# A change to a kernel

A Trainium2 kernel in raw Bass. Each change is traced through the code before it is run; then its result is given, and at the end why.

## The inputs

The reference program's inputs, by name, type and shape:

~~~text
x: float32 [8, 256, 512]
ctx_2048: float32 [8, 256, 512]
g_xattn: float32 [2]
g_ffn: float32 [2]
L0_xattn_time_decay: float32 [512]
L0_xattn_time_first: float32 [512]
L0_ffn_w1: float32 [2048, 512]
L0_ffn_w2: float32 [512, 2048]
L1_xattn_Wq: float32 [512, 512]
L1_xattn_bq: float32 [512]
L1_xattn_Wkv: float32 [512, 1024]
L1_xattn_bkv: float32 [1024]
L1_xattn_Wp: float32 [512, 512]
L1_xattn_bp: float32 [512]
L1_ffn_w1: float32 [1408, 512]
L1_ffn_w2: float32 [1408, 512]
L1_ffn_w3: float32 [512, 1408]
~~~

## The kernel

This version passes the check below. Parts that the changes do not touch are left out, as marked.

~~~python
from contextlib import ExitStack
import numpy as np
import concourse.bass as bass
from concourse import mybir
F32 = mybir.dt.float32
F16 = mybir.dt.float16
BF16 = mybir.dt.bfloat16
U8 = mybir.dt.uint8
U32 = mybir.dt.uint32
ALU = mybir.AluOpType
ACT = mybir.ActivationFunctionType
AX = mybir.AxisListType
P = 128
B, S, D = 8, 256, 512
N = B * S
NT = N // P
DC = D // P
TB = S // P
HID0 = 2048
HID1 = 1408
SLICES = 3 * D // P
HEADS = 16
HD = D // HEADS
LN_EPS = 1e-5
ROUND = 1.5 * 2.0 ** 23
LOW = 2.0 ** -11
GRP = 4
def live(n):
    return not isinstance(n, int) or 0 <= n < NT
def later(n, k):
    return not isinstance(n, int) or n >= k
def over_tiles(eng, body):
    for n in range(GRP):
        body(n, n)
    with eng.Fori(1, NT // GRP) as it:
        for j in range(GRP):
            body(it * GRP + j, j)
    for n in range(NT, NT + GRP):
        body(n, n % GRP)
class Tensors:
    def __init__(self, nc, ctx, prefix):
        self.nc, self.ctx, self.prefix, self.semaphores = nc, ctx, prefix, []
    def sb(self, name, shape, dt=F32):
        return self.ctx.enter_context(self.nc.sbuf_tensor(self.prefix + name, shape, dt))
    def ps(self, name, shape, dt=F32):
        return self.ctx.enter_context(self.nc.psum_tensor(self.prefix + name, shape, dt))
    def sem(self, name):
        s = self.ctx.enter_context(self.nc.semaphore(self.prefix + name))
        self.semaphores.append(s)
        return s
    def block(self):
        self.ctx.callback(self.clear)
        return self.ctx.enter_context(self.nc.Block())
    def clear(self):
        for s in self.semaphores:
            self.nc.gpsimd.sem_clear(s)
        self.nc.all_engine_barrier()
def column(t, i):
    return t[:, bass.ds(i, 1)]
def row_tile(t, n):
    return t[:, bass.ds(n, 1), :].rearrange("p a d -> p (a d)")
# ... lines 62 to 68 left out
        block = t.block()
        x_rows = x
        @block.sync
        def _(sp):
            for k in range(4):
                sp.dma_start(g.X[:, 4 * k:4 * k + 4, :], x_rows[:, 4 * k:4 * k + 4, :]).then_inc(x_in[k], 16)
            sp.dma_start(gates[:, 0:2], g_xattn.rearrange("(a n) -> a n", a=1).broadcast_to([P, 2])).then_inc(g_in, 16)
            sp.dma_start(gates[:, 2:4], g_ffn.rearrange("(a n) -> a n", a=1).broadcast_to([P, 2])).then_inc(g_in, 16)
        @block.gpsimd
        def _(pool):
            pool.memset(g.ident[:], 0.0).then_inc(zeroed, 1)
            pool.memset(g.ones[:], 1.0)
            pool.memset(g.minus_round[:], -ROUND).then_inc(made, 1)
            pool.wait_ge(zeroed, 1)
            pool.affine_select(out=g.ident[:], in_=g.ident[:], compare_op=ALU.not_equal, fill=1.0, base=0,
                               pattern=[[-1, P]], channel_multiplier=1).then_inc(made, 1)
            pool.wait_ge(made, 2)
        @block.scalar
        def _(act):
            act.wait_ge(g_in, 32)
            nc.scalar.activation(g.gate[:], gates[:], ACT.Tanh).then_inc(tanh_done, 1)
            act.wait_ge(tanh_done, 1)
        @block.vector
        def _(dve):
            for n in range(NT):
                if n % 4 == 0:
                    dve.wait_ge(x_in[n // 4], 16)
                last = nc.vector.bn_stats(g.stats[:, n, :], g.X[:, n, :])
            last.then_inc(stats, 1)
            dve.wait_ge(stats, 1)
# ... lines 99 to 101 left out
    mean, diff, var, root, inv, fix = (tmp[:, k, :] for k in range(6))
# ... lines 103 to 130 left out
def wkv_mixer(nc, g, ctx_cols, time_decay, time_first, w1, w2):
# ... lines 132 to 137 left out
    with ExitStack() as ctx:
# ... lines 139 to 158 left out
        raw_in = [t.sem(f"raw_in{k}") for k in range(2)]
# ... lines 160 to 166 left out
        ln_vector, ln_scalar, ln_ready = norm_factors(nc, g, t)
        block = t.block()
# ... lines 169 to 179 left out
        def _(sp):
            sp.dma_start(raw[:, 0, :], time_decay).then_inc(u_in, 16)
            sp.dma_start(raw[:, 1, :], time_first).then_inc(u_in, 16)
            def body(b, j):
                if in_range(b):
                    if later(b, 2):
                        sp.wait_ge(ev_ready, b * 2 - 2)
                    sp.dma_start(C[:, j], ctx_cols[:, :, bass.ds(b * S, S)]).then_inc(c_in[j], 16)
                if isinstance(b, int) and b == 1:
                    for k, w in enumerate((w1, w2)):
                        sp.dma_start(rawW[:, k, :], w.rearrange("p c n -> p (c n)")).then_inc(raw_in[k], 16)
            over_batches(sp, body)
# ... lines 192 to 212 left out
        def _(act):
# ... lines 214 to 228 left out
            def rounding(lo, width, done):
                for k in range(2):
                    ins = nc.scalar.activation(rawW[:, k, bass.ds(lo, width)], rawW[:, k, bass.ds(lo, width)], ACT.Copy,
                                               bias=ROUND, scale=small[:, 1, k:k + 1])
                ins.then_inc(shifted, 1)
                act.wait_ge(shifted, done + 1)
                for k in range(2):
                    ins = nc.scalar.activation(g.W0[:, k, bass.ds(lo, width)], rawW[:, k, bass.ds(lo, width)], ACT.Sign,
                                               bias=g.minus_round[:])
                ins.then_inc(signed, 1)
            def body(b, j):
                if in_range(b):
                    if later(b, 2):
                        act.wait_ge(turned, b * 2 - 2)
                    for k in range(TB):
                        n = b * TB + k
                        ins = nc.scalar.activation(EK[:, j, k, :], row_tile(g.X, n), ACT.Exp,
                                                   bias=column(g.shift, n), scale=column(g.rstd, n))
# ... lines 247 to 281 left out
        def _(pe):
# ... lines 283 to 311 left out
        def _(dve):
# ... lines 313 to 324 left out
            def body(b, j):
# ... lines 326 to 333 left out
                for half in range(2):
# ... lines 335 to 348 left out
                    if half == 0 and in_range(b - 2):
                        m = b - 2
                        dve.wait_ge(y_turned, m * 2 + 2)
                        for k in range(TB):
                            xt = row_tile(g.X, m * TB + k)
# ... lines 354 to 356 left out
                    if in_range(b - 1):
# ... lines 358 to 361 left out
                        nc.vector.scalar_tensor_tensor(out=ND[:, q, 1], in0=ND[:, q, 1], scalar=2.0, in1=R[:, half],
                                                       op0=ALU.subtract, op1=ALU.mult).then_inc(rest, 1)
# ... lines 364 to 377 left out
def bit_ffn(nc, g, w12, w3, w_scratch):
    HC = HID0 // P
    with ExitStack() as ctx:
# ... lines 381 to 383 left out
        XN = t.sb("XN", [P, 2, D])
        XQ = t.sb("XQ", [P, 2, D], F16)
        XT = t.sb("XT", [P, 2, DC, P], F16)
# ... lines 387 to 390 left out
        pH = t.ps("pH", [P, HID0])
        pO = t.ps("pO", [P, 2, D])
        xn, xmax, xstep, xinv, xshift, xq = (t.sem(k) for k in ("xn", "xmax", "xstep", "xinv", "xshift", "xq"))
# ... lines 394 to 398 left out
        waited = t.sem("waited")
# ... lines 400 to 403 left out
        pSize = t.ps("pSize", [P, SLICES])
        raw_in = [t.sem(f"raw_in{k}") for k in range(SLICES)]
        tern_out = [t.sem(f"tern_out{k}") for k in range(2)]
        sized, size_added, winv_step, winv_ready, wshifted, signed = (
            t.sem(k) for k in ("sized", "size_added", "winv_step", "winv", "wshifted", "signed"))
        waited_weights = t.sem("waited_weights")
        ln_vector, ln_scalar, ln_ready = norm_factors(nc, g, t)
        block = t.block()
# ... lines 412 to 417 stand in the diff
            with pool.Fori(0, SLICES // 2) as it:
                for i in range(2):
                    pool.wait_ge(signed, it * 2 + i + 1)
                    pool.dma_start(w_scratch[:, bass.ds(it * 2 + i, 1), :].rearrange("p a n -> p (a n)"),
                                   tern[:, i, :]).then_inc(tern_out[i], 16)
            for i in range(2):
                pool.wait_ge(tern_out[i], SLICES // 2 * 16)
        @block.sync
        def _(sp):
            def hold(semaphore, value):
                sp.wait_ge(semaphore, value)
                sp.sem_inc(waited, 1)
            def body(n, j):
                if live(n):
                    hold(xq, n + 1)
                    if later(n, 2):
                        hold(h_summed, n - 1)
                    sp.dma_start_transpose(XT[:, j % 2], XQ[:, j % 2]).then_inc(xt_in[j % 2], 16)
                if live(n - 1):
                    m, i = n - 1, (j - 1) % 2
                    hold(hq, m + 1)
                    if later(m, 2):
                        hold(o_summed, m - 1)
                    sp.dma_start_transpose(HT[:, i], HQ[:, i]).then_inc(ht_in[i], 16)
            over_tiles(sp, body)
        @block.tensor
        def _(pe):
            def body(n, j):
# ... lines 446 to 464 left out
                if isinstance(n, int) and n == GRP - 1:
                    pe.wait_ge(sized, SLICES)
                    nc.tensor.matmul(pSize[:], g.ones[:], sizes[:], start=True, stop=True).then_inc(size_added, 1)
            over_tiles(pe, body)
        @block.scalar
        def _(act):
            ln_scalar(act)
            def round_slice(k, j):
                if j == 0:
                    act.wait_ge(winv_ready, 1)
                whole = raw[:, bass.ds(k, 1), :].rearrange("p a n -> p (a n)")
                nc.scalar.activation(whole, whole, ACT.Copy, bias=ROUND, scale=column(winv, k)).then_inc(wshifted, 1)
# ... lines 477 to 479 left out
                act.sem_inc(waited_weights, 1)
                nc.scalar.activation(tern[:, j % 2, :], whole, ACT.Sign, bias=g.minus_round[:]).then_inc(signed, 1)
            def body(n, j):
                if live(n - 1):
                    m, r, i = n - 1, (j - 1) % GRP, (j - 1) % 2
                    act.wait_ge(h_summed, m + 1)
                    if later(m, 2):
                        act.wait_ge(hq, m - 1)
                    nc.scalar.activation(H[:, i, :], pH[:], ACT.Gelu, scale=small[:, r, 0, 3:4]).then_inc(gelu_done, 1)
                if isinstance(n, int) and n < GRP:
                    for k in range(n * SLICES // GRP, (n + 1) * SLICES // GRP):
                        act.wait_ge(raw_in[k], 16)
# ... lines 492 to 498 stand in the diff
                    if later(m, 2):
                        act.wait_ge(ht_in[i], (m - i) * 8)
                    nc.scalar.activation(HQ[:, i, :], H[:, i, :], ACT.Copy, bias=-ROUND).then_inc(hq, 1)
            over_tiles(act, body)
        @block.vector
        def _(dve):
            ln_vector(dve)
            dve.wait_ge(ln_ready, 1)
            nc.vector.tensor_tensor(out_gain[:], g.wmean[:, 1:2], g.gate[:, 2:3], ALU.mult).then_inc(gain_ready, 1)
            dve.wait_ge(gain_ready, 1)
            def row_factors(n, which, r, top, step, inv, gain):
                size, unit, back, factor = (small[:, r, which, k:k + 1] for k in range(4))
# ... lines 511 to 513 left out
                nc.vector.reciprocal(back, unit).then_inc(inv, 1)
                nc.vector.tensor_scalar(factor, unit, gain, None, ALU.mult).then_inc(step, 1)
                dve.wait_ge(inv, n + 1)
                return back
# ... lines 518 to 537 left out
            def body(n, j):
                if live(n - 4):
                    m = n - 4
                    xt = row_tile(g.X, m)
                    dve.wait_ge(o_summed, m + 1)
                    nc.vector.scalar_tensor_tensor(out=xt, in0=pO[:, j % 2, :], scalar=small[:, j, 1, 3:4], in1=xt,
                                                   op0=ALU.mult, op1=ALU.add).then_inc(x_done, 1)
                if live(n):
# ... lines 546 to 548 left out
                    nc.vector.tensor_scalar(XN[:, i, :], row_tile(g.X, n), column(g.rstd, n), column(g.shift, n),
                                            ALU.mult, ALU.add).then_inc(xn, 1)
                    dve.wait_ge(xn, n + 1)
                    if later(n, 4):
                        dve.wait_ge(gelu_done, n - 3)
                    nc.vector.tensor_reduce(small[:, j, 0, 0:1], XN[:, i, :], AX.X, ALU.max,
                                            apply_absolute_value=True).then_inc(xmax, 1)
                    back = row_factors(n, 0, j, xmax, xstep, xinv, g.wmean[:, 0:1])
                    nc.vector.tensor_scalar(XN[:, i, :], XN[:, i, :], back, ROUND, ALU.mult, ALU.add).then_inc(xshift, 1)
# ... lines 558 to 560 left out
                    nc.vector.tensor_scalar(XQ[:, i, :], XN[:, i, :], -ROUND, None, ALU.add).then_inc(xq, 1)
                if live(n - 4):
                    m = n - 4
                    dve.wait_ge(x_done, m + 1)
                    nc.vector.bn_stats(g.stats[:, bass.ds(m, 1), :].rearrange("p a s -> p (a s)"),
                                       row_tile(g.X, m)).then_inc(stats, 1)
                if live(n - 1):
                    m, r, i = n - 1, (j - 1) % GRP, (j - 1) % 2
                    dve.wait_ge(gelu_done, m + 1)
                    nc.vector.tensor_reduce(small[:, r, 1, 0:1], H[:, i, :], AX.X, ALU.max,
                                            apply_absolute_value=True).then_inc(hmax, 1)
                    back = row_factors(m, 1, r, hmax, hstep, hinv, out_gain[:])
                    nc.vector.tensor_scalar(H[:, i, :], H[:, i, :], back, ROUND, ALU.mult, ALU.add).then_inc(hshift, 1)
                if isinstance(n, int) and n == GRP - 1:
                    slice_factors()
            over_tiles(dve, body)
            dve.wait_ge(stats, NT)
# ... lines 578 to 635 stand in the diff
            def body(n, j):
                if live(n):
# ... lines 638 to 725 stand in the diff
                    if later(m, 2):
                        act.wait_ge(kt_in[i], (m - i) * 8)
# ... lines 728 to 740 stand in the diff
                    m, i = n - 1, (j - 1) % 2
                    pool.wait_ge(kp0, m + 1)
                    if later(m, 1):
                        pool.wait_ge(kp2, m)
                    nc.gpsimd.tensor_tensor(by_head(KR[:]), by_head(KI[:]), KP[:, i, :, 0, :],
                                            ALU.subtract).then_inc(kr1, 1)
                    pool.wait_ge(kp1, m + 1)
                    nc.gpsimd.tensor_tensor(KP[:, i, :, 2, :], by_head(KR[:]), KP[:, i, :, 1, :],
                                            ALU.subtract).then_inc(kp2, 1)
# ... lines 750 to 775 stand in the diff
                    dve.wait_ge(kmax, n + 1)
                    nc.vector.tensor_scalar(ks[:, 1, :], ks[:, 0, :], 1.0 / 127, 1e-8, ALU.mult, ALU.max).then_inc(kunit, 1)
                    dve.wait_ge(kunit, n + 1)
                    nc.vector.reciprocal(ks[:, 2, :], ks[:, 1, :]).then_inc(kinv, 1)
                    dve.wait_ge(kinv, n + 1)
# ... lines 781 to 803 stand in the diff
                    ins.then_inc(qunit, 1)
                    dve.wait_ge(qunit, m + 1)
                    nc.vector.reciprocal(qs[:, 1, :], qs[:, 3, :]).then_inc(qinv, 1)
                    dve.wait_ge(qinv, m + 1)
                    nc.vector.tensor_scalar(qs[:, 2, :], qs[:, 1, :], QSCALE, None, ALU.mult).then_inc(qback, 1)
                    dve.wait_ge(qback, m + 1)
                    nc.vector.tensor_tensor(by_head(QF[:]), by_head(QF[:]), spread(qs[:, 2, :]), ALU.mult).then_inc(qq, 1)
# ... lines 811 to 844 stand in the diff
LAG = 6
def attention(nc, g, Wp, bp, q_scratch, w_scratch):
    with ExitStack() as ctx:
        t = Tensors(nc, ctx, "at_")
        RING = 4
        wp = t.sb("wp", [P, DC, D])
        bpg, LN = t.sb("bpg", [P, D]), t.sb("LN", [P, 1])
        QT = t.sb("QT", [P, HEADS, P], BF16)
        SS = t.sb("SS", [P, RING, KEYS])
        E = t.sb("E", [P, RING, KEYS], F16)
        ET = t.sb("ET", [P, RING, NT, P], F16)
        top = t.sb("top", [P, HEADS, 2])
        nbias = t.sb("nbias", [P, HEADS, 2])
        total, inv = t.sb("total", [P, HEADS]), t.sb("inv", [P, HEADS])
        NQS = t.sb("NQS", [P, NT, HEADS])
# ... lines 860 to 862 left out
        pS = t.ps("pS", [P, 2, HALF])
        pO = t.ps("pO", [P, 2, 512])
        pT = t.ps("pT", [P, DC, P])
        pP = t.ps("pP", [P, D])
        qt_in = [t.sem(f"qt_in{k}") for k in range(4)]
        et_in = [t.sem(f"et_in{k}") for k in range(RING)]
        w_in, waited, made, nqs, next_in = (t.sem(k) for k in ("w_in", "waited", "made", "nqs", "next_in"))
# ... lines 870 to 873 left out
        block = t.block()
# ... lines 875 to 888 left out
        def _(sp):
            sp.dma_start(wp[:], Wp).then_inc(w_in, 16)
            sp.dma_start(bpg[:], bp.rearrange("(a n) -> a n", a=1).broadcast_to([P, D])).then_inc(w_in, 16)
            def hold(semaphore, value):
                sp.wait_ge(semaphore, value)
                sp.sem_inc(waited, 1)
            def load_queries(q, k):
                if later(q, 1):
                    hold(scored, 2 * unit(q - 1, 4 * k + 3) + 2)
                sp.dma_start(QT[:, 4 * k:4 * k + 4, :],
                             q_scratch[bass.ds(q, 1), :, 4 * k * P:(4 * k + 4) * P]
                             .rearrange("a p (h r) -> p (a h) r", h=4)).then_inc(qt_in[k], 16)
            for k in range(4):
                load_queries(0, k)
            def body(q, h):
                if h % 4 == 0 and isinstance(q, int) and q == 0 and h:
                    load_queries(1, h // 4 - 1)
                if h % 4 == 0 and not isinstance(q, int):
                    load_queries(q + (1 if h else 0), h // 4 - 1 if h else 3)
                if live(q):
                    u = unit(q, h)
                    hold(exped, u + 1)
                    if later(q, 1) or h >= RING:
                        hold(weighed, u - RING + 1)
                    sp.dma_start_transpose(ET[:, h % RING], E[:, h % RING]).then_inc(et_in[h % RING], 16)
# ... lines 914 to 925 left out
        def _(pe):
# ... lines 927 to 982 left out
        def _(dve):
# ... lines 984 to 986 left out
            def body(q, h):
                before = behind(q, h, 1)
# ... lines 989 to 1016 left out
                if h == LAG + 4 + DC and live(done):
                    xt = row_tile(g.X, done)
# ... lines 1019 to 1029 left out
        def _(pool):
# ... lines 1031 to 1035 left out
            def body(q, h):
                if live(q):
                    u = unit(q, h)
                    pool.wait_ge(scaled, u + 1)
                    unit_of = NQS[:, bass.ds(q, 1), h:h + 1].rearrange("p a h -> p (a h)")
                    nc.gpsimd.tensor_tensor(nbias[:, h, 1:2], nbias[:, h, 0:1], unit_of, ALU.mult).then_inc(biased, 1)
                    pool.wait_ge(biased, 2 * u + 1)
                    nc.gpsimd.tensor_tensor(nbias[:, h, 1:2], nbias[:, h, 1:2], LN[:], ALU.add).then_inc(biased, 1)
                    if h == 0:
                        xt = row_tile(g.X, q)
                        nc.gpsimd.tensor_tensor(xt, xt, bpg[:], ALU.add).then_inc(x_biased, 1)
            over_row_tiles(pool, body)
        @block.scalar
        def _(act):
            act.wait_ge(made, 2)
            def body(q, h):
                if live(q):
# ... lines 1053 to 1058 left out
                    nc.scalar.activation(E[:, h % RING].bitcast(U8)[:, 0:2 * KEYS:2], SS[:, h % RING, :], ACT.Exp,
                                         bias=nbias[:, h, 1:2],
# ... lines 1061 to 1070 left out
def gated_ffn(nc, g, out):
    HC = HID1 // P
    with ExitStack() as ctx:
# ... lines 1074 to 1079 left out
        XN, XR = t.sb("XN", [P, D]), t.sb("XR", [P, D])
        XP = t.sb("XP", [P, 2, 2, D], F16)
        XT = t.sb("XT", [P, 2, 2 * DC, P], F16)
# ... lines 1083 to 1087 left out
        xn, xhigh, xrest, xlow, g_summed, sg, hf, hhigh, hrest, hlow, o_summed, x_done = (
            t.sem(k) for k in ("xn", "xhigh", "xrest", "xlow", "g_summed", "sg", "hf", "hhigh", "hrest", "hlow",
                               "o_summed", "x_done"))
# ... lines 1091 to 1093 left out
        waited, wl_ready = t.sem("waited"), t.sem("wl_ready")
        ln_vector, ln_scalar, ln_ready = norm_factors(nc, g, t)
        block = t.block()
        @block.sync
        def _(sp):
            def hold(semaphore, value):
                sp.wait_ge(semaphore, value)
                sp.sem_inc(waited, 1)
            def body(n, j):
                if live(n):
                    hold(xlow, n + 1)
                    if later(n, 2):
                        hold(g_summed, n - 1)
                    sp.dma_start_transpose(XT[:, j % 2], XP[:, j % 2].rearrange("p a d -> p (a d)")).then_inc(xt_in[j % 2], 16)
                if live(n - 1):
                    m, i = n - 1, (j - 1) % 2
                    hold(hlow, m + 1)
                    if later(m, 2):
                        hold(o_summed, m - 1)
                    sp.dma_start_transpose(HT[:, i], HP[:, i].rearrange("p a d -> p (a d)")).then_inc(ht_in[i], 16)
                if live(n - 4):
                    m, i = n - 4, j % 2
                    hold(x_done, m + 1)
                    sp.dma_start(out[:, bass.ds(m, 1), :].rearrange("p a d -> p (a d)"), row_tile(g.X, m)).then_inc(stored[i], 16)
            over_tiles(sp, body)
            for i in range(2):
                sp.wait_ge(stored[i], NT // 2 * 16)
        @block.tensor
        def _(pe):
            def body(n, j):
                if live(n - 1):
                    m, i = n - 1, (j - 1) % 2
                    pe.wait_ge(xt_in[i], (m - i) * 8 + 16)
                    for which in range(2):
                        if later(m, 1):
                            pe.wait_ge((sg, hf)[which], m)
                        for lo in range(0, HID1, 512):
                            width = min(512, HID1 - lo)
# ... lines 1132 to 1153 left out
        def _(act):
# ... lines 1155 to 1178 left out
        def _(dve):
# ... lines 1180 to 1191 left out
            def body(n, j):
# ... lines 1193 to 1197 left out
                if live(n - 1):
# ... lines 1199 to 1207 left out
                    nc.vector.tensor_tensor(HR[:], HF[:], HP[:, i, 0, :], ALU.subtract).then_inc(hrest, 1)
                if live(n - 3):
                    m, i = n - 3, (j - 3) % 2
                    xt = row_tile(g.X, m)
                    dve.wait_ge(o_summed, m + 1)
                    nc.vector.scalar_tensor_tensor(out=xt, in0=pO[:, i, :], scalar=g.gate[:, 3:4], in1=xt,
                                                   op0=ALU.mult, op1=ALU.add).then_inc(x_done, 1)
            over_tiles(dve, body)
def store(nc, g, out):
    with ExitStack() as ctx:
        t = Tensors(nc, ctx, "out_")
        stored = t.sem("stored")
        block = t.block()
        rows = out
        @block.sync
        def _(sp):
            for k in range(4):
                sp.dma_start(rows[:, 4 * k:4 * k + 4, :], g.X[:, 4 * k:4 * k + 4, :]).then_inc(stored, 16)
            sp.wait_ge(stored, 64)
class Shared:
    pass
def layout(i):
    rows = lambda a: np.ascontiguousarray(a.reshape(-1, P, a.shape[-1]).transpose(1, 0, 2))
    both = np.concatenate([i["L1_ffn_w1"], i["L1_ffn_w2"]], axis=0)
    return {
        "x": rows(i["x"]), "ctx_cols": rows(i["ctx_2048"].reshape(N, D).T),
        "g_xattn": i["g_xattn"], "g_ffn": i["g_ffn"],
        "time_decay": np.ascontiguousarray(i["L0_xattn_time_decay"].reshape(DC, P).T),
        "time_first": np.ascontiguousarray(i["L0_xattn_time_first"].reshape(DC, P).T),
        "w1_0": rows(i["L0_ffn_w1"].T), "w2_0": rows(i["L0_ffn_w2"].T),
        "Wq": rows(i["L1_xattn_Wq"]), "bq": i["L1_xattn_bq"], "Wkv": rows(i["L1_xattn_Wkv"]),
        "bkv": i["L1_xattn_bkv"], "Wp": rows(i["L1_xattn_Wp"]), "bp": i["L1_xattn_bp"],
        "w12_1": rows(both.T), "w3_1": rows(i["L1_ffn_w3"].T),
    }
def build(nc, a, out, stage=4):
    with ExitStack() as ctx:
        t = Tensors(nc, ctx, "")
        g = Shared()
        g.X = t.sb("X", [P, NT, D])
        g.stats = t.sb("stats", [P, NT, 6])
        g.rstd, g.shift = t.sb("rstd", [P, NT]), t.sb("shift", [P, NT])
        g.gate = t.sb("gate", [P, 4])
        g.ident, g.ones = t.sb("ident", [P, P]), t.sb("ones", [P, P])
# ... lines 1251 to 1257 stand in the diff
            wkv_mixer(nc, g, a["ctx_cols"], a["time_decay"], a["time_first"], a["w1_0"], a["w2_0"])
            if stage >= 2:
                bit_ffn(nc, g, a["w12_1"], a["w3_1"], w_scratch)
        if stage >= 3:
            g.KT = t.sb("KT", [P, HEADS, N], BF16)
            g.W1 = g.KT[:].rearrange("p h n -> p (h n)").bitcast(F16)
            with ExitStack() as inner:
# ... lines 1265 to 1271 stand in the diff
        else:
            store(nc, g, out)
def kernel(**inputs):
    from concourse import bacc
    from concourse.bass_utils import run_bass_kernel_spmd
    nc = bacc.Bacc("TRN2", target_bir_lowering=False, num_devices=1)
    arrays = {f"in_{k}": v for k, v in layout({k: np.asarray(v) for k, v in inputs.items()}).items()}
    handles = {k[3:]: nc.dram_tensor(k, v.shape, mybir.dt.from_np(v.dtype), kind="ExternalInput").ap()
               for k, v in arrays.items()}
    out = nc.dram_tensor("out_x", (P, NT, D), F32, kind="ExternalOutput").ap()
# ... lines 1282 to 1284 left out
~~~

## The check

Each version is built for the chip and then run in the instruction-level simulator with its race detector on. The run must end, and the outputs must be finite and agree with the reference within bounds. A version can fail by a data race, a semaphore race, a deadlock, NaN or inf, wrong values, a read of memory that it has not written, or a refusal by the build. The simulator fills memory that was never written with NaN and refuses most reads of bytes that still belong to an earlier tile.

## Change 1, to the kernel above

~~~diff
--- before.py
+++ after.py
@@ -412,6 +412,8 @@
         @block.gpsimd
         def _(pool):
             for k in range(SLICES):
+                if k >= 2:
+                    pool.wait_ge(raw_in[k - 2], 16)
                 source = w12[:, k // 2, k % 2 * HID1:(k % 2 + 1) * HID1] if k < 2 * DC else (
                     w3.rearrange("p c n -> p (c n)")[:, (k - 2 * DC) * HID1:(k - 2 * DC + 1) * HID1])
                 pool.dma_start(raw[:, k, :], source).then_inc(raw_in[k], 16)
@@ -492,7 +494,7 @@
                         if k:
                             act.wait_ge(sized, k)
                         nc.scalar.activation(tern[:, 0, :], raw[:, k, :], ACT.Abs, accum_out=sizes[:, k:k + 1]).then_inc(sized, 1)
-                elif live(n):
+                elif later(n, GRP) and live(n):
                     round_slice(n - GRP, j)
                 if live(n - 1):
                     act.wait_ge(hshift, m + 1)
@@ -578,58 +580,31 @@
 ROWS = 4 * HD
 SEG = 4
 QSCALE = float(1.0 / np.sqrt(HD).astype(np.float32))
-def projections(nc, g, ctx_cols, Wq, bq, Wkv, bkv, q_scratch, v_scratch):
+def keys_and_values(nc, g, v, ctx_cols, Wkv, bkv, Wq, bq):
     with ExitStack() as ctx:
-        t = Tensors(nc, ctx, "pr_")
-        wq, wkv = t.sb("wq", [P, DC, D]), t.sb("wkv", [P, DC, 2 * D])
-        bias = t.sb("bias", [P, 3 * D])
+        t = Tensors(nc, ctx, "kv_")
+        wkv = t.sb("wkv", [P, DC, 2 * D])
+        bias = t.sb("bias", [P, 2 * D])
         CT = t.sb("CT", [P, GRP, DC, P])
-        KF, KI = t.sb("KF", [P, D]), t.sb("KI", [P, D])
-        KR = t.sb("KR", [P, D])
+        KF, KI, KR = t.sb("KF", [P, D]), t.sb("KI", [P, D]), t.sb("KR", [P, D])
         KP = t.sb("KP", [P, 2, HEADS, 4, HD], BF16)
-        QP = t.sb("QP", [P, 2, HEADS, 4, HD], BF16)
-        QT = t.sb("QT", [P, 2, HEADS, P], BF16)
-        VF = t.sb("VF", [P, 2, D])
-        VM, VA = t.sb("VM", [P, D]), t.sb("VA", [P, D])
-        XN = t.sb("XN", [P, 2, D])
-        XT = t.sb("XT", [P, 2, DC, P])
-        QF = t.sb("QF", [P, D])
-        ks, qs = t.sb("ks", [P, 3, HEADS]), t.sb("qs", [P, 4, HEADS])
-        vs = t.sb("vs", [P, 2, DC])
-        diag = t.sb("diag", [P, DC, P])
+        VA = t.sb("VA", [P, D])
+        ks = t.sb("ks", [P, 3, HEADS])
         pKV = t.ps("pKV", [P, 2, 2 * D])
-        pQ = t.ps("pQ", [P, 2, D])
-        pXT = t.ps("pXT", [P, DC, P])
-        pV = t.ps("pV", [P, D])
         w_in = t.sem("w_in")
         ct_in = [t.sem(f"ct_in{k}") for k in range(GRP)]
-        q_out = [t.sem(f"q_out{k}") for k in range(2)]
-        qt_in = [t.sem(f"qt_in{k}") for k in range(2)]
-        v_out = [t.sem(f"v_out{k}") for k in range(2)]
-        v_in = [t.sem(f"v_in{k}") for k in range(NT // SEG)]
         kt_in = [t.sem(f"kt_in{k}") for k in range(2)]
         waited, blanks, vm0, vabs = t.sem("waited"), t.sem("blanks"), t.sem("vm0"), t.sem("vabs")
-        kv_summed, xn, x_turned, xt, q_summed = (t.sem(k) for k in ("kv_summed", "xn", "x_turned", "xt", "q_summed"))
-        kf, vf, kmax, kunit, kinv, kq, kround, kf32 = (
-            t.sem(k) for k in ("kf", "vf", "kmax", "kunit", "kinv", "kq", "kround", "kf32"))
+        kv_summed, kf, vf, kmax, kunit, kinv, kq, kround, kf32 = (
+            t.sem(k) for k in ("kv_summed", "kf", "vf", "kmax", "kunit", "kinv", "kq", "kround", "kf32"))
         kp0, kr1, kp1, kp2, vmax = (t.sem(k) for k in ("kp0", "kr1", "kp1", "kp2", "vmax"))
-        qf, qmax, qunit, qinv, qback, qq, qround, qp = (
-            t.sem(k) for k in ("qf", "qmax", "qunit", "qinv", "qback", "qq", "qround", "qp"))
-        v_turned, vtop, vunit, vinv, vdiag, v_spread, vscaled, vi, vsum = (
-            t.sem(k) for k in ("v_turned", "vtop", "vunit", "vinv", "vdiag", "v_spread", "vscaled", "vi", "vsum"))
-        ln_vector, ln_scalar, ln_ready = norm_factors(nc, g, t)
-        back = [wkv[:, 0:2, :], wkv[:, 2:4, :], wq[:]]
-        back = [b.rearrange("p a (c d) -> p (a c) d", d=D) for b in back]
         block = t.block()
         by_head = lambda a: a.rearrange("p (h d) -> p h d", h=HEADS)
         spread = lambda a: a.rearrange("p (h o) -> p h o", o=1).broadcast_to([P, HEADS, HD])
         @block.sync
         def _(sp):
             sp.dma_start(wkv[:], Wkv).then_inc(w_in, 16)
-            sp.dma_start(wq[:], Wq).then_inc(w_in, 16)
-            for k, (b, width) in enumerate(((bkv, 2 * D), (bq, D))):
-                sp.dma_start(bias[:, 2 * D * k:2 * D * k + width],
-                             b.rearrange("(a n) -> a n", a=1).broadcast_to([P, width])).then_inc(w_in, 16)
+            sp.dma_start(bias[:], bkv.rearrange("(a n) -> a n", a=1).broadcast_to([P, 2 * D])).then_inc(w_in, 16)
             def hold(semaphore, value):
                 sp.wait_ge(semaphore, value)
                 sp.sem_inc(waited, 1)
@@ -638,88 +613,37 @@
                     if later(n, GRP):
                         hold(kv_summed, n - GRP + 1)
                     sp.dma_start(CT[:, j], ctx_cols[:, :, bass.ds(n * P, P)]).then_inc(ct_in[j], 16)
-                if live(n - 1):
-                    m, i = n - 1, (j - 1) % 2
-                    hold(vf, m + 1)
-                    sp.dma_start(v_scratch[:, bass.ds(m, 1), :].rearrange("p a d -> p (a d)"), VF[:, i, :]).then_inc(v_out[i], 16)
+                if isinstance(n, int) and n == GRP - 1:
+                    sp.dma_start(v.wq[:], Wq).then_inc(w_in, 16)
+                    sp.dma_start(v.bq[:], bq.rearrange("(a n) -> a n", a=1).broadcast_to([P, D])).then_inc(w_in, 16)
                 if live(n - 2):
                     m, i = n - 2, j % 2
                     hold(kp2, m + 1)
                     sp.dma_start_transpose(g.KT[:, :, bass.ds(m * P, P)],
                                            KP[:, i].rearrange("p h k d -> p (h k d)")).then_inc(kt_in[i], 16)
-                    hold(qp, m + 1)
-                    if later(m, 2):
-                        hold(q_out[i], (m - i) * 8)
-                    sp.dma_start_transpose(QT[:, i], QP[:, i].rearrange("p h k d -> p (h k d)")).then_inc(qt_in[i], 16)
-                if live(n - 3):
-                    m, i = n - 3, (j - 3) % 2
-                    hold(qt_in[i], (m - i) * 8 + 16)
-                    sp.dma_start(q_scratch[bass.ds(m, 1)].rearrange("a p f -> p (a f)"),
-                                 QT[:, i].rearrange("p h r -> p (h r)")).then_inc(q_out[i], 16)
             over_tiles(sp, body)
-            for i in range(2):
-                sp.wait_ge(v_out[i], NT // 2 * 16)
-            sp.wait_ge(q_summed, NT)
-            for s in range(NT // SEG):
-                if s >= len(back):
-                    sp.wait_ge(vi, s - len(back) + 1)
-                sp.dma_start(back[s % len(back)], v_scratch[:, SEG * s:SEG * s + SEG, :]).then_inc(v_in[s], 16)
+            sp.wait_ge(w_in, 64)
             for i in range(2):
                 sp.wait_ge(kt_in[i], NT // 2 * 16)
-                sp.wait_ge(q_out[i], NT // 2 * 16)
         @block.tensor
         def _(pe):
-            pe.wait_ge(w_in, 64)
+            pe.wait_ge(w_in, 32)
             def body(n, j):
                 i = j % 2
                 if live(n):
                     pe.wait_ge(ct_in[j], (n - j) * 4 + 16)
-                    if later(n, 2):
-                        pe.wait_ge(kf, n - 1)
-                        pe.wait_ge(vf, n - 1)
                     for half in range(2):
+                        if later(n, 2):
+                            pe.wait_ge((kf, vf)[half], n - 1)
                         for c in range(DC):
                             ins = nc.tensor.matmul(pKV[:, i, half * D:half * D + D], CT[:, j, c, :],
                                                    wkv[:, c, half * D:half * D + D], start=(c == 0), stop=(c == DC - 1))
                     ins.then_inc(kv_summed, 1)
-                    pe.wait_ge(xn, n + 1)
-                    if later(n, 1):
-                        pe.wait_ge(xt, n)
-                    for c in range(DC):
-                        ins = nc.tensor.transpose(pXT[:, c, :], XN[:, i, c * P:(c + 1) * P], g.ident[:])
-                    ins.then_inc(x_turned, 1)
-                if live(n - 1):
-                    m, i = n - 1, (j - 1) % 2
-                    pe.wait_ge(xt, m + 1)
-                    if later(m, 2):
-                        pe.wait_ge(qf, m - 1)
-                    for c in range(DC):
-                        ins = nc.tensor.matmul(pQ[:, i, :], XT[:, i, c, :], wq[:, c, :], start=(c == 0), stop=(c == DC - 1))
-                    ins.then_inc(q_summed, 1)
             over_tiles(pe, body)
-            pe.wait_ge(vmax, NT)
-            for c in range(DC):
-                ins = nc.tensor.transpose(pXT[:, c, :], VM[:, c * P:(c + 1) * P], g.ident[:])
-            ins.then_inc(v_turned, 1)
-            pe.wait_ge(vdiag, 1)
-            for c in range(DC):
-                ins = nc.tensor.matmul(pV[:, c * P:(c + 1) * P], g.ones[:], diag[:, c, :], start=True, stop=True)
-            ins.then_inc(v_spread, 1)
         @block.scalar
         def _(act):
-            ln_scalar(act)
             act.wait_ge(blanks, 1)
             def body(n, j):
-                if live(n):
-                    i = j % 2
-                    act.wait_ge(x_turned, n + 1)
-                    if later(n, 2):
-                        act.wait_ge(q_summed, n - 1)
-                    nc.scalar.copy(XT[:, i], pXT[:]).then_inc(xt, 1)
-                    act.wait_ge(vf, n + 1)
-                    if later(n, 1):
-                        act.wait_ge(vmax, n)
-                    nc.scalar.activation(VA[:], VF[:, i, :], ACT.Abs).then_inc(vabs, 1)
                 if live(n - 1):
                     m, i = n - 1, (j - 1) % 2
                     act.wait_ge(kf32, m + 1)
@@ -728,13 +652,16 @@
                     nc.scalar.copy(KP[:, i, :, 0, :], by_head(KI[:])).then_inc(kp0, 1)
                     act.wait_ge(kr1, m + 1)
                     nc.scalar.copy(KP[:, i, :, 1, :], by_head(KR[:])).then_inc(kp1, 1)
+                if live(n):
+                    act.wait_ge(vf, n + 1)
+                    if later(n, 1):
+                        act.wait_ge(vmax, n)
+                    nc.scalar.activation(VA[:], row_tile(v.V, n), ACT.Abs).then_inc(vabs, 1)
             over_tiles(act, body)
         @block.gpsimd
         def _(pool):
-            for T in (KP, QP):
-                ins = pool.memset(T[:].rearrange("p a h k d -> p (a h k d)").bitcast(U32), 0)
-            ins.then_inc(blanks, 1)
-            pool.memset(VM[:], 0.0).then_inc(vm0, 1)
+            pool.memset(KP[:].rearrange("p a h k d -> p (a h k d)").bitcast(U32), 0).then_inc(blanks, 1)
+            pool.memset(v.VM[:], 0.0).then_inc(vm0, 1)
             pool.wait_ge(blanks, 1)
             def body(n, j):
                 if live(n - 1):
@@ -750,26 +677,17 @@
             over_tiles(pool, body)
         @block.vector
         def _(dve):
-            ln_vector(dve)
-            dve.wait_ge(ln_ready, 1)
-            dve.wait_ge(w_in, 64)
+            dve.wait_ge(w_in, 32)
             dve.wait_ge(vm0, 1)
-            dve.wait_ge(blanks, 1)
             def body(n, j):
                 if live(n):
                     i = j % 2
-                    if later(n, 2):
-                        dve.wait_ge(x_turned, n - 1)
-                    nc.vector.tensor_scalar(XN[:, i, :], row_tile(g.X, n), column(g.rstd, n), column(g.shift, n),
-                                            ALU.mult, ALU.add).then_inc(xn, 1)
                     dve.wait_ge(kv_summed, n + 1)
                     if later(n, 1):
                         dve.wait_ge(kf32, n)
                     nc.vector.tensor_tensor(KF[:], pKV[:, i, 0:D], bias[:, 0:D], ALU.add).then_inc(kf, 1)
-                    if later(n, 2):
-                        dve.wait_ge(v_out[i], (n - i) * 8)
-                        dve.wait_ge(vabs, n - 1)
-                    nc.vector.tensor_tensor(VF[:, i, :], pKV[:, i, D:2 * D], bias[:, D:2 * D], ALU.add).then_inc(vf, 1)
+                    nc.vector.tensor_tensor(row_tile(v.V, n), pKV[:, i, D:2 * D], bias[:, D:2 * D],
+                                            ALU.add).then_inc(vf, 1)
                     dve.wait_ge(kf, n + 1)
                     nc.vector.tensor_reduce(ks[:, 0, :], by_head(KF[:]), AX.X, ALU.max,
                                             apply_absolute_value=True).then_inc(kmax, 1)
@@ -781,23 +699,165 @@
                     nc.vector.tensor_tensor(by_head(KF[:]), by_head(KF[:]), spread(ks[:, 2, :]), ALU.mult).then_inc(kq, 1)
                     dve.wait_ge(kq, n + 1)
                     nc.vector.tensor_scalar(KF[:], KF[:], ROUND, ROUND, ALU.add, ALU.subtract).then_inc(kround, 1)
-                if live(n - 1):
-                    m, i = n - 1, (j - 1) % 2
-                    dve.wait_ge(vabs, m + 1)
-                    nc.vector.tensor_tensor(VM[:], VM[:], VA[:], ALU.max).then_inc(vmax, 1)
-                    dve.wait_ge(q_summed, m + 1)
-                    if later(m, 1):
-                        dve.wait_ge(qp, m)
-                    nc.vector.tensor_tensor(QF[:], pQ[:, i, :], bias[:, 2 * D:3 * D], ALU.add).then_inc(qf, 1)
-                    dve.wait_ge(qf, m + 1)
-                    nc.vector.tensor_reduce(qs[:, 0, :], by_head(QF[:]), AX.X, ALU.max,
-                                            apply_absolute_value=True).then_inc(qmax, 1)
-                if live(n):
                     dve.wait_ge(kround, n + 1)
                     if later(n, 1):
                         dve.wait_ge(kr1, n)
                     nc.vector.tensor_tensor(by_head(KI[:]), by_head(KF[:]), spread(ks[:, 1, :]), ALU.mult).then_inc(kf32, 1)
-                if live(n - 1):
+                    dve.wait_ge(vabs, n + 1)
+                    nc.vector.tensor_tensor(v.VM[:], v.VM[:], VA[:], ALU.max).then_inc(vmax, 1)
+                    dve.wait_ge(vmax, n + 1)
+            over_tiles(dve, body)
+def queries_and_value_steps(nc, g, v, q_scratch):
+    with ExitStack() as ctx:
+        t = Tensors(nc, ctx, "qr_")
+        QP = t.sb("QP", [P, 2, HEADS, 4, HD], BF16)
+        QT = t.sb("QT", [P, 2, HEADS, P], BF16)
+        XN = t.sb("XN", [P, 2, D])
+        XT = t.sb("XT", [P, 2, DC, P])
+        QF = t.sb("QF", [P, D])
+        qs = t.sb("qs", [P, 4, HEADS])
+        vs = t.sb("vs", [P, 2, DC])
+        diag = t.sb("diag", [P, DC, P])
+        VINV = t.sb("VINV", [P, D])
+        pQ = t.ps("pQ", [P, 2, D])
+        pXT = t.ps("pXT", [P, DC, P])
+        pVM = t.ps("pVM", [P, DC, P])
+        pV = t.ps("pV", [P, D])
+        q_out = [t.sem(f"q_out{k}") for k in range(2)]
+        qt_in = [t.sem(f"qt_in{k}") for k in range(2)]
+        waited, blanks = t.sem("waited"), t.sem("blanks")
+        xn, x_turned, xt, q_summed = (t.sem(k) for k in ("xn", "x_turned", "xt", "q_summed"))
+        qf, qmax, qunit, qinv, qback, qq, qround, qp = (
+            t.sem(k) for k in ("qf", "qmax", "qunit", "qinv", "qback", "qq", "qround", "qp"))
+        v_turned, vtop, vunit, vinv, vdiag, v_spread, vinv_ready, vscaled, vi, vsum = (
+            t.sem(k) for k in ("v_turned", "vtop", "vunit", "vinv", "vdiag", "v_spread", "vinv_ready", "vscaled",
+                               "vi", "vsum"))
+        ln_vector, ln_scalar, ln_ready = norm_factors(nc, g, t)
+        block = t.block()
+        by_head = lambda a: a.rearrange("p (h d) -> p h d", h=HEADS)
+        spread = lambda a: a.rearrange("p (h o) -> p h o", o=1).broadcast_to([P, HEADS, HD])
+        @block.sync
+        def _(sp):
+            def hold(semaphore, value):
+                sp.wait_ge(semaphore, value)
+                sp.sem_inc(waited, 1)
+            def body(n, j):
+                if live(n - 2):
+                    m, i = n - 2, j % 2
+                    hold(qp, 2 * m + 2)
+                    if later(m, 2):
+                        hold(q_out[i], (m - i) * 8)
+                    sp.dma_start_transpose(QT[:, i], QP[:, i].rearrange("p h k d -> p (h k d)")).then_inc(qt_in[i], 16)
+                if live(n - 3):
+                    m, i = n - 3, (j - 3) % 2
+                    hold(qt_in[i], (m - i) * 8 + 16)
+                    sp.dma_start(q_scratch[bass.ds(m, 1)].rearrange("a p f -> p (a f)"),
+                                 QT[:, i].rearrange("p h r -> p (h r)")).then_inc(q_out[i], 16)
+            over_tiles(sp, body)
+            for i in range(2):
+                sp.wait_ge(q_out[i], NT // 2 * 16)
+        @block.tensor
+        def _(pe):
+            for c in range(DC):
+                ins = nc.tensor.transpose(pVM[:, c, :], v.VM[:, c * P:(c + 1) * P], g.ident[:])
+            ins.then_inc(v_turned, 1)
+            def body(n, j):
+                i = j % 2
+                if live(n - 2):
+                    m = n - 2
+                    pe.wait_ge(xt, m + 1)
+                    if later(m, 2):
+                        pe.wait_ge(qf, m - 1)
+                    for c in range(DC):
+                        ins = nc.tensor.matmul(pQ[:, i, :], XT[:, i, c, :], v.wq[:, c, :], start=(c == 0), stop=(c == DC - 1))
+                    ins.then_inc(q_summed, 1)
+                if live(n):
+                    pe.wait_ge(xn, n + 1)
+                    if later(n, 1):
+                        pe.wait_ge(xt, n)
+                    for c in range(DC):
+                        ins = nc.tensor.transpose(pXT[:, c, :], XN[:, i, c * P:(c + 1) * P], g.ident[:])
+                    ins.then_inc(x_turned, 1)
+                if isinstance(n, int) and n == 1:
+                    pe.wait_ge(vdiag, 1)
+                    for c in range(DC):
+                        ins = nc.tensor.matmul(pV[:, c * P:(c + 1) * P], g.ones[:], diag[:, c, :], start=True, stop=True)
+                    ins.then_inc(v_spread, 1)
+            over_tiles(pe, body)
+        @block.scalar
+        def _(act):
+            ln_scalar(act)
+            act.wait_ge(blanks, 1)
+            def body(n, j):
+                i = j % 2
+                if live(n):
+                    act.wait_ge(x_turned, n + 1)
+                    if later(n, 2):
+                        act.wait_ge(q_summed, n - 1)
+                    nc.scalar.copy(XT[:, i], pXT[:]).then_inc(xt, 1)
+                if isinstance(n, int) and n == 1:
+                    act.wait_ge(v_spread, 1)
+                    nc.scalar.copy(VINV[:], pV[:]).then_inc(vinv_ready, 1)
+                if live(n - 2):
+                    m = n - 2
+                    act.wait_ge(qround, m + 1)
+                    for k in range(1, 3):
+                        ins = nc.scalar.copy(QP[:, i, :, k, :], QP[:, i, :, 0, :])
+                    ins.then_inc(qp, 2)
+            over_tiles(act, body)
+        @block.gpsimd
+        def _(pool):
+            pool.memset(QP[:].rearrange("p a h k d -> p (a h k d)").bitcast(U32), 0).then_inc(blanks, 1)
+            pool.wait_ge(blanks, 1)
+            pool.wait_ge(vinv_ready, 1)
+            def body(n, j):
+                if live(n - 4):
+                    value = row_tile(v.V, n - 4)
+                    nc.gpsimd.tensor_tensor(value, value, VINV[:], ALU.mult).then_inc(vscaled, 1)
+            over_tiles(pool, body)
+        @block.vector
+        def _(dve):
+            dve.wait_ge(v_turned, 1)
+            nc.vector.tensor_reduce(vs[:, 0, :], pVM[:], AX.X, ALU.max).then_inc(vtop, 1)
+            dve.wait_ge(vtop, 1)
+            nc.vector.tensor_scalar(g.VS[:], vs[:, 0, :], 1.0 / 127, 1e-8, ALU.mult, ALU.max).then_inc(vunit, 1)
+            dve.wait_ge(vunit, 1)
+            nc.vector.reciprocal(vs[:, 1, :], g.VS[:]).then_inc(vinv, 1)
+            dve.wait_ge(vinv, 1)
+            for c in range(DC):
+                ins = nc.vector.tensor_scalar(diag[:, c, :], g.ident[:], vs[:, 1, c:c + 1], None, ALU.mult)
+            ins.then_inc(vdiag, 1)
+            ln_vector(dve)
+            dve.wait_ge(ln_ready, 1)
+            dve.wait_ge(blanks, 1)
+            def body(n, j):
+                i = j % 2
+                if live(n):
+                    if later(n, 2):
+                        dve.wait_ge(x_turned, n - 1)
+                    nc.vector.tensor_scalar(XN[:, i, :], row_tile(g.X, n), column(g.rstd, n), column(g.shift, n),
+                                            ALU.mult, ALU.add).then_inc(xn, 1)
+                if live(n - 4):
+                    m = n - 4
+                    dve.wait_ge(vscaled, m + 1)
+                    ints = row_tile(g.VI, m)
+                    nc.vector.tensor_scalar(ints, row_tile(v.V, m), ROUND, ROUND, ALU.add, ALU.subtract).then_inc(vi, 1)
+                    if j:
+                        total = g.VSUM[:].rearrange("p s d -> p (s d)")[:, bass.ds((m - j) * (D // SEG), D)]
+                        before = row_tile(g.VI, m - 1) if j == 1 else total
+                        dve.wait_ge(vi, m + 1)
+                        if j > 1:
+                            dve.wait_ge(vsum, m)
+                        nc.vector.tensor_tensor(total, before, ints, ALU.add).then_inc(vsum, 2 if j == 3 else 1)
+                if live(n - 2):
+                    m = n - 2
+                    dve.wait_ge(q_summed, m + 1)
+                    if later(m, 1):
+                        dve.wait_ge(qround, m)
+                    nc.vector.tensor_tensor(QF[:], pQ[:, i, :], v.bq[:], ALU.add).then_inc(qf, 1)
+                    dve.wait_ge(qf, m + 1)
+                    nc.vector.tensor_reduce(qs[:, 0, :], by_head(QF[:]), AX.X, ALU.max,
+                                            apply_absolute_value=True).then_inc(qmax, 1)
                     dve.wait_ge(qmax, m + 1)
                     for unit in (qs[:, 3, :], g.QS[:, bass.ds(m, 1), :].rearrange("p a h -> p (a h)")):
                         ins = nc.vector.tensor_scalar(unit, qs[:, 0, :], QSCALE / 127, 1e-8, ALU.mult, ALU.max)
@@ -811,34 +871,10 @@
                     dve.wait_ge(qq, m + 1)
                     if later(m, 2):
                         dve.wait_ge(qt_in[i], (m - i) * 8)
-                    for k in range(3):
-                        ins = nc.vector.tensor_scalar(QP[:, i, :, k, :], by_head(QF[:]), ROUND, ROUND, ALU.add, ALU.subtract)
-                    ins.then_inc(qp, 1)
+                    nc.vector.tensor_scalar(QP[:, i, :, 0, :], by_head(QF[:]), ROUND, ROUND, ALU.add,
+                                            ALU.subtract).then_inc(qround, 1)
             over_tiles(dve, body)
-            dve.wait_ge(v_turned, 1)
-            nc.vector.tensor_reduce(vs[:, 0, :], pXT[:], AX.X, ALU.max).then_inc(vtop, 1)
-            dve.wait_ge(vtop, 1)
-            nc.vector.tensor_scalar(g.VS[:], vs[:, 0, :], 1.0 / 127, 1e-8, ALU.mult, ALU.max).then_inc(vunit, 1)
-            dve.wait_ge(vunit, 1)
-            nc.vector.reciprocal(vs[:, 1, :], g.VS[:]).then_inc(vinv, 1)
-            dve.wait_ge(vinv, 1)
-            for c in range(DC):
-                ins = nc.vector.tensor_scalar(diag[:, c, :], g.ident[:], vs[:, 1, c:c + 1], None, ALU.mult)
-            ins.then_inc(vdiag, 1)
-            dve.wait_ge(v_spread, 1)
-            for s in range(NT // SEG):
-                part = back[s % len(back)]
-                dve.wait_ge(v_in[s], 16)
-                inv = pV[:].rearrange("p (a d) -> p a d", a=1).broadcast_to([P, SEG, D])
-                nc.vector.tensor_tensor(part, part, inv, ALU.mult).then_inc(vscaled, 1)
-                dve.wait_ge(vscaled, s + 1)
-                nc.vector.tensor_scalar(g.VI[:, SEG * s:SEG * s + SEG, :], part, ROUND, ROUND, ALU.add,
-                                        ALU.subtract).then_inc(vi, 1)
-                dve.wait_ge(vi, s + 1)
-                for k in range(1, SEG):
-                    before = g.VI[:, SEG * s, :] if k == 1 else g.VSUM[:, s, :]
-                    nc.vector.tensor_tensor(g.VSUM[:, s, :], before, g.VI[:, SEG * s + k, :], ALU.add).then_inc(vsum, 1)
-                    dve.wait_ge(vsum, (SEG - 1) * s + k)
+            dve.wait_ge(vsum, NT)
 LN255 = float(np.log(255.0))
 KEYS = N
 HALF = KEYS // 2
@@ -1251,7 +1287,6 @@
         g.wmean, g.minus_round = t.sb("wmean", [P, 5]), t.sb("minus_round", [P, 1])
         load_inputs(nc, g, a["x"], a["g_xattn"], a["g_ffn"])
         q_scratch = nc.dram_tensor("q_scratch", (NT, P, HEADS * P), BF16, kind="Internal").ap()
-        v_scratch = nc.dram_tensor("v_scratch", (P, NT, D), F32, kind="Internal").ap()
         w_scratch = nc.dram_tensor("w_scratch", (P, SLICES, HID1), F16, kind="Internal").ap()
         with ExitStack() as inner:
             g.W0 = Tensors(nc, inner, "").sb("W0", [P, 2, DC * HID0], F16)
@@ -1265,7 +1300,12 @@
                 t = Tensors(nc, inner, "")
                 g.VI, g.VSUM = t.sb("VI", [P, NT, D], F16), t.sb("VSUM", [P, NT // SEG, D], F16)
                 g.QS, g.VS = t.sb("QS", [P, NT, HEADS]), t.sb("VS", [P, DC])
-                projections(nc, g, a["ctx_cols"], a["Wq"], a["bq"], a["Wkv"], a["bkv"], q_scratch, v_scratch)
+                with ExitStack() as innermost:
+                    v, tv = Shared(), Tensors(nc, innermost, "")
+                    v.V, v.VM, v.wq, v.bq = (tv.sb(k, shape) for k, shape in (
+                        ("V", [P, NT, D]), ("VM", [P, D]), ("wq", [P, DC, D]), ("bq", [P, D])))
+                    keys_and_values(nc, g, v, a["ctx_cols"], a["Wkv"], a["bkv"], a["Wq"], a["bq"])
+                    queries_and_value_steps(nc, g, v, q_scratch)
                 attention(nc, g, a["Wp"], a["bp"], q_scratch, w_scratch)
         if stage >= 4:
             gated_ffn(nc, g, out)
~~~

### Trace

1. Hunks in order.
- `bit_ffn` pool: new `pool.wait_ge(raw_in[k - 2], 16)` before weight load k.
- `bit_ffn` act: `elif live(n)` becomes `elif later(n, GRP) and live(n)`.
- `projections` becomes `keys_and_values`: V stays in SBUF as `v.V`; `VF`, the V DRAM round trip and the Q work leave; `wq`/`bq` loads move to n == 3; `w_in` thresholds become 32 and 64; PE waits per half; `VM` becomes `v.VM`.
- New `queries_and_value_steps`: buffers QP, QT, XN, XT, QF, diag, VINV; PSUM pQ, pXT, pVM, pV; `qp` counted by two; Pool scales V; DVE rounds V into `g.VI` and sums into `g.VSUM` with `vsum`.
- `build`: `v_scratch` dropped; an inner stack holds V, VM, wq, bq across both functions.

2. The `bit_ffn` waits. Each `raw_in[k]` is raised once by 16 by its own load, so load k waits for load k-2, and loads 0 and 1 wait for nothing. The loads printed depend on no other engine, so no cycle. The `elif` follows `if isinstance(n, int) and n < GRP`, so an integer n there is already at least 4, and a loop value makes `later` true. Nothing changes.

3. Does SBUF still hold the keys phase? Bytes per partition: X 32768, stats 384, rstd and shift 128, gate 16, ident and ones 1024, wmean and minus_round 24: 34344. KT 65536, VI 16384, VSUM 4096, QS 1024, VS 16: 121400. V 32768, VM 2048, wq 8192, bq 2048: 166456. Then wkv 16384, bias 4096, CT 8192, KF/KI/KR 6144, KP 8192, VA 2048, ks 192: 211704. The Trainium skill's SBUF page gives about 208 KiB usable, so about 1,100 bytes remain. The old phase, from its printed buffers, took 121400 + 90592 = 211992 and was accepted, so the new phase is smaller. The query phase adds 31008 to 166456, 197464. Its PSUM is pQ 2 banks, pXT 1, pVM 1, pV 1; pKV in the other phase is 4. Space closes.

4. `w_in` in the keys phase: can the wq and bq loads satisfy the waits for 32 early? The first two loads give 32. SP reaches the other two at n == 3, after `hold(kp2, 1)` at n == 2. `kp2` at 1 needs `kf32`, which needs DVE past `dve.wait_ge(w_in, 32)` and PE past its own wait through `kv_summed`. Both waits are already over. SP ends with `sp.wait_ge(w_in, 64)`, so wq and bq have landed before the next block.

5. The keys loop, n = 0: PE fills pKV[0], `kv_summed` 1. DVE writes KF (`kf` 1) and V row 0 (`vf` 1), goes on to `kf32` 1, then waits `vabs` 1. ACT, with no n-1 work, sees `vf` 1 and writes VA. DVE takes the maximum into VM, which Pool cleared behind `vm0`.
At n = 1 DVE posts `vf` 2 before it waits `kr1` 1; ACT sees `kf32` 1, writes KP part 0, Pool posts `kr1` 1, ACT finishes part 1, then sees `vf` 2 and posts `vabs` 2. No cycle: everything ACT does before `vabs` depends on DVE work placed before the wait.
VA is rewritten only after `vmax` n; KI only after `kr1` n, and Pool's `kr1` operation itself follows `kp0`. KF waits `kf32` n. At n = 2 PE waits `kf` 1 for half 0 and `vf` 1 for half 1, each a separate 2 KiB bank. The middle trips repeat this by shift. Part of ACT's wait before KP, the first lines of the n-1 branch, is only partly printed, but the `kt_in` wait is there.

6. Start of the query phase. PE transposes `v.VM` into pVM, one bank; DVE reduces it after `v_turned`, makes `g.VS`, the reciprocal and `diag`, each behind its semaphore. PE at n == 1 waits `vdiag` and writes pV; ACT copies pV to VINV behind `v_spread`; Pool waits `vinv_ready`. Pool then touches only SBUF, which matters because it has no PSUM access. DVE posts `xn` 1 and 2 without needing PE, so PE and ACT pass n = 0 and 1.

7. The Q path. At n = 2, m = 0, i = 0: PE waits `xt` 1, does pQ[0], `q_summed` 1, then transposes XN tile 2 after `xt` 2. ACT waits `x_turned` 3 and `q_summed` 1, then copies. DVE writes QF, scales it, rounds into QP part 0, `qround` 1. ACT copies parts 1 and 2 and its last copy adds 2 to `qp`; the Trainium skill's PSUM page calls the ScalarE queue strict FIFO. SP's `hold(qp, 2 * m + 2)` wants 2. At m = 2 DVE waits `qt_in[0]` 16, so slot 0 was read by its transpose first, and ACT writes parts 1 and 2 only after `qround` 3. QF is rewritten only after `qround` m. This count of two agrees with its wait.

8. `vsum` was also given an uneven increment. Do its counts agree with its waits? The lines are `if j > 1: dve.wait_ge(vsum, m)` and `.then_inc(vsum, 2 if j == 3 else 1)`, under `if j:`. Here m = n - 4 and j = n % 4, so j = m % 4.
- n = 4, m = 0, j = 0: Pool scales row 0, `vscaled` 1; DVE rounds, `vi` 1. No sum, `vsum` 0.
- n = 5, m = 1, j = 1: waits `vi` 2, adds rows 0 and 1, no `vsum` wait; increment is 1, so `vsum` = 1.
- n = 6, m = 2, j = 2: after `vi` 3, DVE executes `dve.wait_ge(vsum, 2)`. `vsum` is 1.

9. Can anything else raise `vsum`? Its only increment in the function is that same DVE instruction; the next one stands behind the blocked wait in DVE's own stream. The semaphore comes from `t.sem` and no other engine increments it. So the wait for 2 can never be met. The segment total is 1 + 1 + 2 = 4, and the final `dve.wait_ge(vsum, NT)` wants 16, so the total would balance; only the placement of the extra unit leaves j = 2 one short. A register-valued m does not alter this: with it = 1 and j = 2, it * 4 + 2 - 4 = 2.

10. Do the other engines stop as well? DVE at n = 6 does the V part before `dve.wait_ge(q_summed, m + 1)` for its Q tile 4. With DVE stopped, `qf`, `qround` and further `xn` cease, so PE, ACT and SP run out of work in turn, and the block never ends.

11. The rest, briefly: the VSUM offset (m - j) * 128 is 512 times the segment, which is right; Pool's in-place scaling of V is read only after `vscaled`; `g.VI` row m - 1 is covered by `vi` m + 1.

12. Ranking. Space, the `w_in` threshold, the KP and QP chains and the new PSUM tiles close, and no race precedes the stop. The self-wait at j == 2 of the first segment occurs on every schedule. The forecast is a hang of DVE in `queries_and_value_steps`, waiting for `vsum` 2 while it stands at 1.

Verdict before the run: it deadlocks (chance of passing: 3 in 100).

### Result

The version deadlocked.

~~~text
DeadlockException: Deadlock detected!
simulate(): machine quiescent with 8 timeline(s) still parked — deadlock:
  Core 0: DVE waits for an instruction of its own.
  The program has branches, so an instruction said to be still to come may never run.
  Core 0: DVE is stuck at I-3650 (TensorTensor, kernel.py:851): qr_vsum (Sem242) is 1 and must be >= 2. DVE I-3590 (TensorTensor, kernel.py:851) adds 1 on each pass of its loop, and DVE is stuck in that loop at I-3650; 5 more instructions would add to it.
  Core 0: PE is stuck at I-3273 (EventSemaphore, just before kernel.py:779): qr_xn (Sem221) is 7 and must be >= 8. DVE I-3505 (TensorScalarPtr, kernel.py:838) adds 1 on each pass of its loop, and DVE is stuck in that loop at I-3650; 3 more instructions would add to it.
  Core 0: PL is stuck at I-3797 (EventSemaphore, just before kernel.py:56): barrier_Pool_Activation_PE_DVE_SP_gather (Sem96) is 0 and must be >= 4. SP I-3794 (Drain, just after kernel.py:754) would add 1, but comes 31 instructions after I-3109, where SP is stuck; 23 more instructions would add to it.
  Core 0: SP is stuck at I-3109 (EventSemaphore, just before kernel.py:750): qr_qp (Sem232) is 8 and must be >= 10. ACT I-3331 (TensorCopy, kernel.py:805) adds 2 on each pass of its loop, and ACT is stuck in that loop at I-3346; 5 more instructions would add to it.
  Core 0: ACT is stuck at I-3346 (TensorCopy, kernel.py:805): qr_qround (Sem231) is 4 and
~~~

## Trying a fix

Step 8 found it: DVE's stuck I-3650 is its j == 2 sum, with `qr_vsum` 1 against 2, and PE's `qr_xn` of 7 places it at n = 6. The surplus unit belongs on j == 1; the other doubled count, `qp`, agrees with its wait.

~~~diff
--- before.py
+++ after.py
@@ -849,5 +849,5 @@
                         if j > 1:
                             dve.wait_ge(vsum, m)
-                        nc.vector.tensor_tensor(total, before, ints, ALU.add).then_inc(vsum, 2 if j == 3 else 1)
+                        nc.vector.tensor_tensor(total, before, ints, ALU.add).then_inc(vsum, 2 if j == 1 else 1)
                 if live(n - 2):
                     m = n - 2
~~~

For segment s, `vsum` enters at 4s, becomes 4s + 2 after j == 1 and 4s + 3 after j == 2, exactly the waits at j == 2 and j == 3; it leaves at 4s + 4, so the final 16 holds. No increment can arrive early, since DVE alone posts them, and space is unchanged. What remains is a fault in the later row tiles or in `attention`, which the stop kept from running; the printed Q and V chains show none. Chance of passing: 90 in 100.

The patched version passed the check.

The pass confirms that the patched lines let DVE through all four groups and that `attention` and what follows hold in the simulator; the patched version was not run on a chip. The patch cures the fault: the total stays 16, the sums keep their order, and no overlap or part of the change is given up. The threshold of `dve.wait_ge(vsum, m)` is another place where the count could be matched.

## Why change 1 failed

A wait for at least a count can be met only by increments that do not stand behind it in its own stream. Before the change each sum posted one unit and was followed by `dve.wait_ge(vsum, (SEG - 1) * s + k)`, a threshold equal to what had been posted. The Trainium skill's page on debugging hangs lists unsatisfiable semaphore waits as a cause, so a chip would hang too (not run).

The trace in hindsight. The forecast was right. Step 8 decided it, and step 9 closed it by finding no other source of `vsum`. The result bears out step 10: `qr_qround` at 4 places DVE before Q tile 4.

Step 6 is false in "DVE posts `xn` 1 and 2 without needing PE": DVE first executes `dve.wait_ge(v_turned, 1)`, which PE's opening transposes raise. No cycle follows, since PE does those first.

Step 5 is false where it says that ACT's wait before KP is only partly printed: `act.wait_ge(kf32, m + 1)` stands in the diff, and the `kt_in` wait that follows it stands in the kernel, directly before the first copy.

Step 3 leaves out any buffers inside `norm_factors`, which the old phase and the query phase call and the keys phase does not. The changed version was built and ran as far as the deadlock, so its space holds.

To carry over. When a semaphore gets uneven increments so that its total fits a final wait, tabulate the running count before each intermediate wait, because a matching total does not show that each step's threshold is reachable.
